# A change to a kernel

A Trainium2 kernel in raw Bass. Each change is traced through the code before it is run; then its result is given, and at the end why.

## The inputs

From the reference program:

~~~python
kernel_name = 'mk_perceiver_d2_seqx_r2_9d626f'
~~~

The reference program's inputs, by name, type and shape:

~~~text
x: float32 [8, 64, 512]
ctx_1024: float32 [8, 1601, 512]
mask_BxS2_bk0: bool [8, 1601]
L0_xattn_wq: float32 [512, 512]
L0_xattn_bq: float32 [512]
L0_xattn_wk: float32 [512, 512]
L0_xattn_bk: float32 [512]
L0_xattn_wv: float32 [512, 512]
L0_xattn_bv: float32 [512]
L0_xattn_wo: float32 [512, 512]
L0_xattn_bo: float32 [512]
L0_attn_Wq: float32 [16, 32, 32]
L0_attn_Wp: float32 [512, 512]
L0_attn_bp: float32 [512]
L0_ffn_gate_w: float32 [64, 512]
L0_ffn_gate_bias: float32 [64]
L0_ffn_Wg: float32 [64, 352, 512]
L0_ffn_Wu: float32 [64, 352, 512]
L0_ffn_Wd: float32 [64, 512, 352]
L0_ffn_Sg: float32 [704, 512]
L0_ffn_Su: float32 [704, 512]
L0_ffn_Sd: float32 [512, 704]
L1_xattn_Wq: float32 [512, 512]
L1_xattn_bq: float32 [512]
L1_xattn_Wkv: float32 [512, 1024]
L1_xattn_bkv: float32 [1024]
L1_xattn_Wo: float32 [512, 512]
L1_xattn_bo: float32 [512]
L1_attn_Wq: float32 [512, 512]
L1_attn_Wk: float32 [512, 512]
L1_attn_Wv: float32 [512, 512]
L1_attn_Wo: float32 [512, 512]
L1_attn_bo: float32 [512]
L1_ffn_rhs: float32 [512, 512]
~~~

## The kernel

This version passes the check below. Parts that the changes do not touch are left out, as marked.

~~~python
from contextlib import ExitStack
import numpy as np
import concourse.bass as bass
from concourse import mybir
F32 = mybir.dt.float32
F32R = mybir.dt.float32r
BF16 = mybir.dt.bfloat16
I32 = mybir.dt.int32
U32 = mybir.dt.uint32
U8 = mybir.dt.uint8
ALU = mybir.AluOpType
ACT = mybir.ActivationFunctionType
AX = mybir.AxisListType
RMAX = bass.bass_isa.ReduceOp.max
P = 128
B, S1, D, S2 = 8, 64, 512, 1601
T = B * S1
NT = T // P
NC = D // P
H, HD = 16, 32
NP = H // 2
E, I, TOPK, NG, TG = 64, 352, 8, 8, 4
# ... lines 23 to 29 left out
KC = [(0, 384), (384, 384), (768, 384), (1152, 449)]
KW = [384, 384, 384, 512]
KN = [384, 384, 384, 450]
# ... lines 33 to 39 left out
def perceiver(nc, a, out):
    acc = [nc.dram_tensor(f"moe_acc{i}", (T + P, D), F32, kind="Internal").ap() for i in range(2)]
    xrow = nc.dram_tensor("moe_rows", (T + P, D), F32, kind="Internal").ap()
    with ExitStack() as ctx:
        def sb(name, shape, dt=F32):
            return ctx.enter_context(nc.sbuf_tensor(name, shape, dt))
# ... lines 46 to 49 left out
        with nc.sbuf_tensor("qbd", [P, NC, B, P], F32) as qbd:
            pass
        qbd_r = sb("qbd_r", [P, NC, B, P], F32R)
# ... lines 53 to 55 left out
        bias_c = sb("bias_c", [P, 4, NC])
# ... lines 57 to 71 left out
        with nc.sbuf_tensor("R0", [P, 13400], F32) as R0:
# ... lines 73 to 75 left out
        with nc.sbuf_tensor("S", [P, S_N], F32) as S:
            pass
        S_r = sb("S_r", [P, S_N], F32R)
        R1 = S[:, 0:14200]
# ... lines 80 to 83 left out
        PS = ctx.enter_context(nc.psum_tensor("PS", [P, 8, 512], F32))
# ... lines 85 to 96 left out
        m = Arena(R1, 3 * P + D)
# ... lines 98 to 106 left out
        gu_at = [(flat4(qbd), flat4(qbd_r), 0), (R1, S_r, WGU1_AT)] + [(R0, R0_r, i * NC * 2 * I) for i in range(2)]
# ... lines 108 to 110 left out
        m.at = 2 * NC * 2 * I
# ... lines 112 to 127 left out
        m = Arena(R1)
# ... lines 129 to 144 left out
        idx8f = m.view(NT * 8)
        eq = m.view(NT, 8, E)
        sel = m.view(NT, E)
        slotm = m.view(NT, E)
        wsum = m.view(NT)
        wnorm = m.view(NT)
        wk = m.view(NT * 8)
        slk = m.view(NT * 8)
        sdiv = m.view(NT * 8)
        smod = m.view(NT * 8)
        tokv = m.view(NT * 8)
        cnt = m.view(E)
        ntile = m.view(E)
        cum = m.view(E)
        base = m.view(E)
        cmp64 = m.view(E)
        assert m.at <= H_EVEN, m.at
        m = Arena(R1, H_ODD)
        eqt = m.view(NT, 8, E)
        eqB = m.view(8, NCOL)
        assert m.at <= WGU1_AT, m.at
        oneA = [Arena(R1, H_ODD + i * 8 * P).view(8, P) for i in range(2)]
        twoB = [Arena(R1, 896 + i * 16 * NCOL).view(8, 2, NCOL) for i in range(2)]
        iotap = sb("iotap", [P, 1])
        pad_row = sb("pad_row", [P, 1])
        tok_id = sb("tok_id", [P, NT])
        idx_tab = sb("idx_tab", [P, NCOL], I32)
        w_tab = sb("w_tab", [P, NCOL])
        gcol = sb("gcol", [P, NBUF], I32)
        scol = sb("scol", [P, NBUF], I32)
        eot = sb("eot", [P, 2])
        eot_row = sb("eot_row", [1, P], I32)
        n_iter = sb("n_iter", [1, 1], I32)
        m = Arena(R0)
        vx = [m.view(KT_N, D // 2) for _ in range(2)]
        x_odd = Arena(R0, m.at).view(NT, D)
        sx = [m.view(S2) for _ in range(4)]
        assert m.at <= 13400, m.at
        def chunks(region, at):
            return [region[:, at + NC * k0:at + NC * (k0 + w)].rearrange("p (c k) -> p c k", c=NC)
                    for (k0, _), w in zip(KC, KW)]
# ... lines 186 to 194 stand in the diff
        pTx = [[S[:, 14200 + i * 4 * P:14200 + (i + 1) * 4 * P].rearrange("p (a b) -> p a b", a=4)
                for i in (2 * turn, 2 * turn + 1)] for turn in range(2)]
        mx4 = sb("mx4", [P, 2, 4])
        same_q = sb("same_q", [P, S1])
        own_head = sb("own_head", [P, 2, 2, HD])
        spread = sb("spread", [P, P])
        zsum = sb("zsum", [P, S1])
        nmx = sb("nmx", [P, 2])
        rsx = sb("rsx", [P, 2])
        rix = sb("rix", [P, 2])
        m = Arena(R0)
        rhs = m.view(NC, D)
        rabs = m.view(D)
        rscale = m.view(D)
        lscale = m.view(NT)
        linv = m.view(NT)
        assert m.at <= KT_N * D // 2
        rtmp = m.view(NC, D)
        lq = m.view(NC, T // 2).bitcast(BF16)
        m = Arena(R1, 3 * P + D + 4 * NC * T)
        xd = m.view(NT, D)
        rq = m.view(NC, D // 2).bitcast(BF16)
        assert m.at <= 2 * NC * SP
        ld_x = sem("ld_x"); ld_l0kv = [sem(f"ld_l0kv{c}") for c in range(NC)]; ld_vb0 = sem("ld_vb0"); ld_bo0 = sem("ld_bo0"); ld_l0v = sem("ld_l0v"); ld_l0q = sem("ld_l0q"); ld_l0o = sem("ld_l0o")
        ld_bias = sem("ld_bias"); ld_small = sem("ld_small"); ld_p = sem("ld_p"); ld_boa = sem("ld_boa")
        ld_gate = sem("ld_gate"); ld_sh = sem("ld_sh"); ld_l1q = sem("ld_l1q"); ld_l1o = sem("ld_l1o")
        ld_l1a = sem("ld_l1a"); ld_l1ao = sem("ld_l1ao"); ld_bo1 = sem("ld_bo1"); ld_boa1 = sem("ld_boa1")
        ld_rhs = sem("ld_rhs"); ld_wkv = sem("ld_wkv"); ld_vb1 = sem("ld_vb1")
        consts = sem("consts"); pool_seq = sem("pool_seq"); dve_seq = sem("dve_seq")
        mv_ready = sem("mv_ready"); rstd_ready = sem("rstd_ready"); xn_ready = sem("xn_ready"); xt_made = sem("xt_made"); xT_ready = sem("xT_ready")
        xb_ready = sem("xb_ready"); q_made = sem("q_made"); q_ready = sem("q_ready")
        k_made = sem("k_made"); k_ready = sem("k_ready"); v_made = sem("v_made"); v_ready = sem("v_ready")
        sc_made = sem("sc_made"); sm_ready = sem("sm_ready"); p_ready = sem("p_ready"); pn_ready = sem("pn_ready")
        pt_made = sem("pt_made"); pt_act = sem("pt_act"); pv_made = sem("pv_made")
        zt_ready = sem("zt_ready")
        pj_made = sem("pj_made"); x_ready = sem("x_ready")
        wbd_ready = sem("wbd_ready"); zpad_set = sem("zpad_set"); rix_ready = sem("rix_ready"); dve_x = sem("dve_x")
        dve_seq3 = sem("dve_seq3"); dve_seq4 = sem("dve_seq4"); pool_seq4 = sem("pool_seq4")
        ff_x = sem("ff_x"); ff_y = sem("ff_y")
        lg_made = sem("lg_made"); lg_exp = sem("lg_exp"); sel_ready = sem("sel_ready"); rank_made = sem("rank_made")
        ab_ready = sem("ab_ready"); tab_made = sem("tab_made"); eot_ready = sem("eot_ready")
# ... lines 236 to 245 left out
        w_hi = sem("w_hi"); w_lo = sem("w_lo"); hi_ready = sem("hi_ready"); lo_ready = sem("lo_ready"); lo0_ready = sem("lo0_ready")
        pads_set = sem("pads_set"); kx_made = sem("kx_made"); kh_ready = sem("kh_ready"); kl_ready = sem("kl_ready"); vx_made = sem("vx_made"); vx_ready = sem("vx_ready")
        q_taken = sem("q_taken"); qh_set = sem("qh_set"); ql_ready = sem("ql_ready"); sx_made = sem("sx_made"); sx_read = sem("sx_read"); sx_max = sem("sx_max")
# ... lines 249 to 261 left out
        def count(eng, value):
            return value if isinstance(value, int) else eng.snap(eng.to_reg(value))
        MV = [0, NT, 2 * NT, 3 * NT, 3 * NT + 1, 4 * NT + 1]
        tile = lambda t: slice(t * P, (t + 1) * P)
# ... lines 266 to 269 left out
        def ln_scale(dve, n, t):
            dve.wait_ge(rstd_ready, MV[n] + t + 1)
            nc.vector.tensor_scalar((xd if n >= 4 else xn)[:, t, :], x[:, t, :], mv[:, t, 0:1], rstd[:, t:t + 1],
                                    ALU.subtract, ALU.mult).then_inc(xn_ready, 1)
# ... lines 274 to 277 left out
        def out_bias(pool, n, t):
            pool.wait_ge(xn_ready, NT * n + t + 1)
            nc.gpsimd.tensor_tensor(x[:, t, :], x[:, t, :], bias_r[:, :], ALU.add).then_inc(xb_ready, 1)
# ... lines 281 to 283 left out
        def add_out_bias(pool, n):
            pool.wait_ge(xn_ready, NT * (n + 1))
            nc.gpsimd.tensor_tensor(x[:, :, :], x[:, :, :],
                                    bias_r[:, :].unsqueeze(1).to_broadcast([P, NT, D]), ALU.add).then_inc(xb_ready, 1)
# ... lines 288 to 309 left out
        def q_dve(dve, L, bias, bank=4):
            for dc in range(NC):
                dve.wait_ge(q_made, NC * L + dc + 1)
                src = PS[:, bank + dc, :].rearrange("p (b q) -> p b q", b=B)
                for h in range(2):
                    last = nc.vector.tensor_scalar(qbd[:, dc, :, h * S1:(h + 1) * S1], src, bias_c[:, bias, dc:dc + 1],
# ... lines 316 to 325 left out
        def heads_apart(src, t):
            src = src.rearrange("p c (b q) -> p c b q", b=2)
            for h in range(2):
                last = nc.vector.tensor_scalar(qbd[:, :, 2 * t:2 * t + 2, h * S1:(h + 1) * S1], src,
                                               halfmask[:, h:h + 1], None, ALU.mult)
            return last
        def scores_of(pe, k, t):
            if k:
                pe.wait_ge(sm_ready, k)
            for par in range(2):
                b = 2 * t + par
                for m in (0, 4, 1, 5, 2, 6, 3, 7):
                    r, dc = 64 * (m // 4), m % 4
                    c0 = (2 * dc + par) * S1
                    last = nc.tensor.matmul(PS[:, SC_B + m // 4, c0:c0 + S1],
                                            qbd[r:r + 64, dc, b, :], kT[r:r + 64, dc, b * S1:(b + 1) * S1],
# ... lines 342 to 353 left out
        def p_times_v(pe, k, t):
            pe.wait_ge(pt_act, k + 1)
            for g in range(4):
                for par in range(2):
                    r = slice(64 * par, 64 * par + 64)
# ... lines 359 to 387 left out
        def shifted(dve, link, k, masked):
# ... lines 389 to 393 left out
            if masked:
                link(nc.vector.tensor_tensor(sv, src, causal[:, :].unsqueeze(1).unsqueeze(1)
# ... lines 396 to 398 left out
            nc.vector.tensor_tensor(sv, src, mx.unsqueeze(3).to_broadcast([P, NP, 2, S1]),
                                    ALU.subtract).then_inc(sm_ready, 1)
        def normed(dve, link, k):
# ... lines 402 to 405 left out
            nc.vector.tensor_tensor(sv, sv, rinv[:, :].rearrange("p (a b) -> p a b", a=NP).unsqueeze(3)
                                    .to_broadcast([P, NP, 2, S1]), ALU.mult).then_inc(pn_ready, 1)
        def x_added(dve, k, t, biased):
            dve.wait_ge(pj_made, k + 1)
            dve.wait_ge(xb_ready, biased)
            nc.vector.tensor_tensor(x[:, t, :], x[:, t, :], PS[:, O_B, :], ALU.add).then_inc(x_ready, 1)
            dve.wait_ge(x_ready, k + 1)
        def first_sync(sp):
# ... lines 414 to 416 left out
            sp.dma_start(bias_c[:, :, :], a["bias_c"]).then_inc(ld_bias, 16)
# ... lines 418 to 432 left out
            sp.wait_ge(xb_ready, NT)
# ... lines 434 to 448 left out
        def first_pool(pool):
# ... lines 450 to 455 left out
            for h in range(2):
                r = slice(64 * h, 64 * h + 64)
                link(nc.gpsimd.affine_select(out=causal[r, :], in_=causal[r, :], compare_op=ALU.is_ge, fill=NEG,
                                             base=0, pattern=[[-1, S1]], channel_multiplier=1))
            for g in range(4):
                r = slice(32 * g, 32 * g + 32)
# ... lines 462 to 488 left out
            for g in range(4):
                r = slice(32 * g, 32 * g + 32)
# ... lines 491 to 701 left out
        def first_act(act):
            act.wait_ge(ld_bias, 16)
            for dc in range(NC):
                act.wait_ge(k_made, dc + 1)
                nc.scalar.activation(kT[:, dc, :], PS[:, dc, :], ACT.Identity,
                                     bias=bias_c[:, 1, dc:dc + 1]).then_inc(k_ready, 1)
# ... lines 708 to 787 left out
        def first_dve(dve):
# ... lines 789 to 797 left out
            def queries_b(L, t):
                if L == 0:
                    dve.wait_ge(q_made, t + 1)
                    dve.wait_ge(ld_bias, 16)
                    for dc in range(NC):
                        src = PS[:, Q_B, dc * P:(dc + 1) * P].rearrange("p (b q) -> p b q", b=2)
                        for h in range(2):
                            last = nc.vector.tensor_scalar(qbd[:, dc, 2 * t:2 * t + 2, h * S1:(h + 1) * S1], src,
                                                           bias_c[:, 0, dc:dc + 1], halfmask[:, h:h + 1],
# ... lines 807 to 893 left out
            link(nc.vector.tensor_tensor(choice, scores, gbias[:, :].unsqueeze(1).to_broadcast([P, NT, E]), ALU.add))
# ... lines 895 to 907 left out
            link(nc.vector.tensor_tensor(
                eqg, iota128[:, 0:NG].unsqueeze(1).unsqueeze(3).to_broadcast([P, NT, NG, TG]),
                gidxf[:, :, 0:TG].unsqueeze(2).to_broadcast([P, NT, NG, TG]), ALU.is_equal))
            link(nc.vector.tensor_reduce(gmask.rearrange("p (a b) -> p a b", a=NT), eqg, AX.X, ALU.max))
            link(nc.vector.tensor_tensor(
                tmp64.rearrange("p a (g k) -> p (a g) k", g=NG), choice.rearrange("p a (g k) -> p (a g) k", g=NG),
                gmask.unsqueeze(2).to_broadcast([P, NT * NG, 8]), ALU.mult))
# ... lines 915 to 923 left out
            link(nc.vector.tensor_tensor(eqf, iota128[:, 0:E].unsqueeze(1).to_broadcast([P, NT * 8, E]),
                                         idx8f.unsqueeze(2).to_broadcast([P, NT * 8, E]), ALU.is_equal))
# ... lines 926 to 933 left out
            link(nc.vector.tensor_tensor(tmp64, tmp64, wnorm.unsqueeze(2).to_broadcast([P, NT, E]), ALU.mult))
            link(nc.vector.tensor_tensor(eqt, eq, tmp64.unsqueeze(2).to_broadcast([P, NT, 8, E]), ALU.mult))
# ... lines 936 to 944 left out
            link(nc.vector.tensor_tensor(base, cum, ntile, ALU.subtract))
            link(nc.vector.tensor_scalar(base, base, float(P), None, ALU.mult))
            link(nc.vector.tensor_tensor(slotm, PS[:, 0, 0:NT * E].rearrange("p (a b) -> p a b", a=NT),
                                         base.unsqueeze(1).to_broadcast([P, NT, E]), ALU.add))
# ... lines 949 to 953 left out
            link(nc.vector.tensor_tensor(eqt, eq, slotm.unsqueeze(2).to_broadcast([P, NT, 8, E]), ALU.mult))
# ... lines 955 to 960 left out
            link(nc.vector.tensor_tensor(tokv.rearrange("p (a b) -> p a b", a=NT),
                                         tok_id[:, :].unsqueeze(2).to_broadcast([P, NT, 8]),
                                         smod.rearrange("p (a b) -> p a b", a=NT), ALU.subtract))
# ... lines 964 to 971 left out
            for t in range(NT):
                k8 = slice(8 * t, 8 * t + 8)
# ... lines 974 to 977 left out
                nc.vector.tensor_tensor(oneA[t % 2], iota128.unsqueeze(1).to_broadcast([P, 8, P]),
                                        smod[:, k8].unsqueeze(2).to_broadcast([P, 8, P]), ALU.is_equal)
                link(nc.vector.tensor_tensor(eqB, iota128[:, 0:NCOL].unsqueeze(1).to_broadcast([P, 8, NCOL]),
                                             sdiv[:, k8].unsqueeze(2).to_broadcast([P, 8, NCOL]), ALU.is_equal))
                nc.vector.tensor_tensor(twoB[t % 2][:, :, 0, :], eqB,
                                        tokv[:, k8].unsqueeze(2).to_broadcast([P, 8, NCOL]), ALU.mult)
                nc.vector.tensor_tensor(twoB[t % 2][:, :, 1, :], eqB,
                                        wk[:, k8].unsqueeze(2).to_broadcast([P, 8, NCOL]),
# ... lines 986 to 1006 left out
        def column(r, k):
            return slice(NBUF * r + k, NBUF * r + k + 1) if isinstance(r, int) else bass.ds(NBUF * r + k, 1)
        SEQ = ["v0 k0 T0 k1 s0 v1 T1 k2 s1 v2 P0 P1 T2 z0 k3 s2 v3 v4 T3 s3 v5 v6 P2 P3",
               "v7 k0 T0 k1 s0 v8 T1 k2 s1 v9 P0 P1 T2 z0 k3 s2 v10 v11 T3 s3 P2 P3",
               "k0 k1 T0 s0 k2 T1 s1 k3 P0 P1 T2 z0 s2 T3 v12 s3 P2 P3",
               "v0 v1 k0 v2 T0 k1 s0 v3 v4 T1 k2 s1 v5 v6 v7 P0 P1 T2 z0 k3 s2 v8 v9 v10 T3 s3 v11 v12 P2 P3"]
        PRE = ["k0 v0 v1 v2 k1 v3 v4 v5 v6 v7 v8 v9 v10 v11", "s0 k2 s1 k3 v12 s2 s3"]
# ... lines 1014 to 1022 left out
        plan = lambda b, dc: PRE_MADE if isinstance(b, int) and b < 0 else MADE[dc]
        group_of = lambda b, dc, w: AT[dc] + plan(b, dc).index(w)
        bank_of = lambda b, dc, w: 6 + group_of(b, dc, w) % 2
        chunk_of = lambda w: w[1] if w[0] == "k" else min(w[1] // 3, 3)
        key_half = lambda b, dc: 4 * b + dc + 1
        value_unit = lambda b, dc: 2 * b + (2 if dc == 3 else 1)
        def xattn_sync(sp):
            def load_ctx(b, bv):
                for c, (k0, n) in enumerate(KC):
                    sp.wait_ge(kx_made, 4 * (4 * b - 1) + c + 1)
                    if c == 3:
                        sp.wait_ge(vx_made, 2 * KT_N * b)
                    sp.dma_start(ctx_raw[c][:, :, 0:n],
                                 a["ctxT"][bv, :, :, k0:k0 + n].rearrange("e p c k -> (e p) c k")
                                 ).then_inc(ctx_ld[c], 16)
            sp.wait_ge(mask_set, 1)
            sp.dma_start(mask8[:, :], a["mask"][1:2, :].to_broadcast([P, S2])).then_inc(mask_ld, 16)
            load_ctx(1, slice(1, 2))
            for b in range(2, B):
                sp.wait_ge(ld_l1q, 16)
                sp.wait_ge(mask_set, b)
                sp.dma_start(mask8[:, :], a["mask"][b:b + 1, :].to_broadcast([P, S2])).then_inc(mask_ld, 16)
                load_ctx(b, slice(b, b + 1))
            sp.wait_ge(pvx_made, 4 * B - 2)
            sp.dma_start(rhs, a["l1_rhs"]).then_inc(ld_rhs, 16)
            sp.wait_ge(kx_made, 4 * 4 * B)
            for g in range(4):
                for odd in range(2):
                    r = slice(HD * (2 * odd + g // 2), HD * (2 * odd + g // 2 + 1))
                    sp.dma_start(slot[0][HD * g:HD * g + HD, odd::2, :], a["l1_wo"][r, g % 2::2, :]).then_inc(ld_l1o, 16)
            sp.dma_start(slot[1][:, :, :], a["l1a_wk"]).then_inc(ld_l1a, 16)
            sp.wait_ge(vx_made, KT_N * 2 * B)
            sp.dma_start(slot[3][:, :, :], a["l1a_wv"]).then_inc(ld_l1a, 16)
            sp.dma_start(slot[2][:, :, :], a["l1a_wq"]).then_inc(ld_l1a, 16)
            sp.wait_ge(xb_ready, 2 * NT + 1)
            sp.dma_start(bias_r[:, :], a["l1a_bo"].to_broadcast([P, D])).then_inc(ld_boa1, 16)
            sp.wait_ge(pj1_made, NT)
            sp.dma_start(slot[0][:, :, :], a["l1a_wo"]).then_inc(ld_l1ao, 16)
        def rest(lo, raw, hi, s, sem_in, n):
            nc.gpsimd.wait_ge(sem_in, n)
            nc.gpsimd.tensor_tensor(lo, raw, hi.bitcast(F32), ALU.subtract).then_inc(s, 1)
        def ctx_rest(b, c):
            n = KC[c][1]
            rest(ctx_lo[c][:, :, 0:n], ctx_raw[c][:, :, 0:n], ctx_hi[c][:, :, 0:n], lo_ready, hi_ready, 4 * b + c + 1)
        def xattn_pool(pool):
# ... lines 1068 to 1083 stand in the diff
            pool.wait_ge(q_ready, 2 * NC + 1)
            take_q(0, 0, 0)
            pool.wait_ge(q_ready, 2 * NC + 2)
# ... lines 1087 to 1092 stand in the diff
                take_q(0, dc, 0)
            for b in range(1, B):
                pool.wait_ge(q_ready, 3 * NC)
                pool.wait_ge(sx_made, 32 * b - 8)
# ... lines 1097 to 1102 stand in the diff
        def xattn_pe(pe):
            def group(b, dc, w):
                kind, i = w
                at, bank, made = group_of(b, dc, w), bank_of(b, dc, w), plan(b, dc)
                need = chunk_of(w)
                if dc == 3 and need > max([-1] + [chunk_of(v) for v in made[:made.index(w)]]):
                    if made is not PRE_MADE:
                        pe.wait_ge(lo_ready, 4 * b + need + 2)
                    elif need:
                        pe.wait_ge(lo0_ready, 2 * need)
                    else:
                        pe.wait_ge(lo_ready, 1)
                if not (made is PRE_MADE and made.index(w) < 2):
                    if made is PRE_MADE:
                        b2, dc2, (kind2, i2) = b, dc, made[made.index(w) - 2]
                    elif b == 0 and at < 2:
                        b2, dc2, (kind2, i2) = -1, 3, PRE_MADE[at - 2]
# ... lines 1120 to 1126 stand in the diff
                    n = KN[i]
                    f0 = (dc + 1) % 4 * P
                    for cc in range(NC):
                        for w3, x3 in ((wkv_hi, ctx_hi), (wkv_lo, ctx_hi), (wkv_hi, ctx_lo)):
                            last = nc.tensor.matmul(PS[:, bank, 0:n], w3[0][:, cc, f0:f0 + P],
                                                    x3[i][:, cc, 0:n],
                                                    start=(cc == 0 and w3 is wkv_hi and x3 is ctx_hi),
                                                    stop=(cc == NC - 1 and x3 is ctx_lo))
                    last.then_inc(kx_made, 1)
                else:
                    f0, k0 = (0 if dc == 3 else 256), i * P - KC[need][0]
                    for cc in range(NC):
                        for w3, x3 in ((wkv_hi, ctx_hi), (wkv_hi, ctx_lo), (wkv_lo, ctx_hi)):
                            last = nc.tensor.matmul(PS[:, bank, 0:256], x3[need][:, cc, k0:k0 + P],
                                                    w3[1][:, cc, f0:f0 + 256],
                                                    start=(cc == 0 and w3 is wkv_hi and x3 is ctx_hi),
                                                    stop=(cc == NC - 1 and w3 is wkv_lo))
                    last.then_inc(vx_made, 1)
            def score(b, dc, c):
# ... lines 1146 to 1162 stand in the diff
                else:
                    group(b, dc, w)
            def turn_p(b, dc, p, tg):
                u = 4 * b + dc
                if tg == 0:
                    pe.wait_ge(px_ready, 2 * u + p + 1)
                if u or tg:
                    pe.wait_ge(ptx_dve if p else ptx_act, 4 * u + tg)
                for i, kt in enumerate(KTS[tg]):
                    n = rows(kt)
                    last = nc.tensor.transpose(PS[0:n, 2 + p, i * P:(i + 1) * P],
                                               sx[2 * (dc % 2) + p][:, kt * P:kt * P + n], ident[:, :])
                last.then_inc(ptx_made, 1)
            def pv(b, dc, tg):
                u, hf = 4 * b + dc, dc // 2
                pe.wait_ge(ptx_act, 4 * u + tg + 1)
                pe.wait_ge(ptx_dve, 4 * u + tg + 1)
                if tg == 0:
                    pe.wait_ge(zx_ready, u + 1)
                    if dc % 2 == 0:
                        pe.wait_ge(vx_ready, KT_N * (2 * b + hf + 1) - hf)
                if tg == 3 and dc == 2:
                    pe.wait_ge(vx_ready, KT_N * (2 * b + hf + 1))
                for i, kt in enumerate(KTS[tg]):
                    n = rows(kt)
                    for g in range(4):
                        c0 = 128 * (dc % 2) + HD * g
                        last = nc.tensor.matmul(PS[HD * g:HD * g + HD, 4, 0:S1], vx[hf][0:n, kt, c0:c0 + HD],
                                                pTx[tg % 2][g // 2][0:n, i, S1 * (g % 2):S1 * (g % 2) + S1],
                                                start=(kt == 0), stop=(kt == KT_N - 1))
                if tg == 3:
                    last.then_inc(pvx_made, 1)
            def sums(b, dc):
                pe.wait_ge(spread_set, 4 * b + dc + 1)
                nc.tensor.matmul(PS[:, 5, 0:S1], spread[:, :], same_q[:, :], start=True, stop=True).then_inc(rx_made, 1)
            def unit(b, dc):
                for w in SEQ[dc]:
                    if w[0] == "T":
                        turn_p(b, dc, 0, w[1])
                        turn_p(b, dc, 1, w[1])
                    elif w[0] == "P":
                        pv(b, dc, w[1])
                    elif w[0] == "z":
                        sums(b, dc)
                    else:
                        token(b, dc, w)
            pe.wait_ge(w_lo, 2)
            for w in PRE[0]:
                token(-1, 3, w)
            xt_pe(pe, 3)
            pe.wait_ge(ld_l1q, 16)
            q_pe(pe, wq1, 3, 2, bank=2)
            pe.wait_ge(pads_set, 3)
            for w in PRE[1]:
                token(-1, 3, w)
            for b in range(B - 1):
                for dc in range(4):
                    unit(b, dc)
            for dc in range(3):
                unit(B - 1, dc)
            return turn_p, pv, sums
        def ctx_high(b, c):
            nc.scalar.wait_ge(ctx_ld[c], 16 * (b + 1))
            n = KC[c][1]
            nc.scalar.copy(ctx_hi[c][:, :, 0:n], ctx_raw[c][:, :, 0:n]).then_inc(hi_ready, 1)
        def xattn_act(act):
            def key_high(b, dc, c):
# ... lines 1230 to 1237 stand in the diff
            def ex(h, dc, p):
                act.wait_ge(sx_max, 2 * h + p + 1)
                v = sx[2 * (dc % 2) + p][:, 0:S2]
                nc.scalar.activation(v, v, ACT.Exp, scale=SC, bias=nmx[:, p:p + 1],
                                     accum_out=rsx[:, p:p + 1]).then_inc(px_ready, 1)
            def turned(u, tg):
                n, w = (P, 4 * P) if tg < 3 else (rows(KT_N - 1), P)
                act.wait_ge(ptx_made, 8 * u + 2 * tg + 1)
                nc.scalar.copy(pTx[tg % 2][0][0:n, :, :].rearrange("p a b -> p (a b)")[:, 0:w],
                               PS[0:n, 2, 0:w]).then_inc(ptx_act, 1)
            def unit(b, dc):
                u = 4 * b + dc
                fetch = dc >= 2 and b < B - 1
                for w in SEQ[dc]:
                    if w[0] == "T":
                        turned(u, w[1])
                    else:
                        token(b, dc, w)
                    if fetch and w in ([("T", 0)] if dc == 3 else [("T", 0), ("T", 1), ("T", 2)]):
                        ctx_high(b + 1, 3 if dc == 3 else w[1])
                for p in range(2):
                    ex(u + 1, dc + 1, p)
            ctx_high(0, 2)
            ctx_high(0, 3)
            for w in PRE[0]:
                token(-1, 3, w)
            xt_copy(act, nc.scalar.copy, 3, (0, 2))
            for w in PRE[1]:
                token(-1, 3, w)
            for p in range(2):
                ex(0, 0, p)
            for b in range(B - 1):
                for dc in range(4):
                    unit(b, dc)
            for dc in range(3):
                unit(B - 1, dc)
            return turned
        def xattn_dve(dve):
            link = Chain(dve, dve_seq3)
            seq = dve_x
            def v_out(b, dc, i):
                n, hf = rows(i), 0 if dc == 3 else 1
                dve.wait_ge(vx_made, KT_N * value_unit(b, dc) + i + 1)
                nc.vector.tensor_tensor(vx[hf][0:n, i, :], PS[0:n, bank_of(b, dc, ("v", i)), 0:256],
# ... lines 1282 to 1292 stand in the diff
                    made = count(dve, 8 * h + 2 * c + p + 1)
                    dve.wait_ge(ld_vb1, 16)
                    dve.wait_ge(sx_made, made)
                    nc.vector.tensor_tensor_reduce(out=sx[2 * ((dc + 1) % 2) + p][:, k0:k0 + n], in0=PS[:, p, 0:n],
                                                   in1=maskadd[:, k0:k0 + n], scale=1.0, scalar=-3e38, op0=ALU.add,
                                                   op1=ALU.max, accum_out=mx4[:, p, c:c + 1]).then_inc(sx_read, 1)
                if c == 3:
                    for p in range(2):
                        dve.wait_ge(sx_read, 8 * h + 7 + p)
                        nc.vector.tensor_reduce(nmx[:, p:p + 1], mx4[:, p, :], AX.X, ALU.max).then_inc(seq, 1)
                        dve.wait_ge(seq, 2 * h + p + 1)
                        nc.vector.tensor_scalar(nmx[:, p:p + 1], nmx[:, p:p + 1], -SC, None,
                                                ALU.mult).then_inc(sx_max, 1)
            def token(b, dc, w):
                {"k": key_low, "v": v_out, "s": masked}[w[0]](b, dc, w[1])
            def set_mask(b, c):
                k0, n = KC[c]
                dve.wait_ge(mask_ld, 16 * (b + 1))
                done, value = (mask_set, b + 1) if c == 3 else (mask_part, 3 * b + c + 1)
                nc.vector.tensor_scalar(maskadd[:, k0:k0 + n], mask8[:, k0:k0 + n], NEG, None,
                                        ALU.mult).then_inc(done, 1)
                dve.wait_ge(done, value)
            def divisors(u):
                dve.wait_ge(px_ready, 2 * u + 2)
                nc.vector.reciprocal(rix[:, :], rsx[:, :]).then_inc(rix_ready, 1)
                dve.wait_ge(rix_ready, u + 1)
                nc.vector.tensor_tensor(spread[:, :].rearrange("p (a m) -> p a m", a=2),
                                        own_head[:, :, :, :].rearrange("p a h d -> p a (h d)"),
                                        rix[:, :].unsqueeze(2).to_broadcast([P, 2, 2 * HD]),
                                        ALU.mult).then_inc(spread_set, 1)
            def turned(u, tg):
                n, w = (P, 4 * P) if tg < 3 else (rows(KT_N - 1), P)
                dve.wait_ge(ptx_made, 8 * u + 2 * tg + 2)
                nc.vector.tensor_copy(pTx[tg % 2][1][0:n, :, :].rearrange("p a b -> p (a b)")[:, 0:w],
                                      PS[0:n, 3, 0:w]).then_inc(ptx_dve, 1)
            def z_out(b, dc):
                u = 4 * b + dc
                dve.wait_ge(rx_made, u + 1)
                dve.wait_ge(pvx_made, u + 1)
                nc.vector.tensor_copy(zsum[:, :], PS[:, 5, 0:S1]).then_inc(zs_ready, 1)
                dve.wait_ge(zs_ready, u + 1)
# ... lines 1334 to 1347 left out
            def tokens(b):
                return slice(S1 * b, S1 * b + S1) if isinstance(b, int) else bass.ds(S1 * b, S1)
# ... lines 1350 to 1354 left out
            def first_rest(c, h):
                n, half = KC[c][1], slice(NC // 2 * h, NC // 2 * h + NC // 2)
                dve.wait_ge(hi_ready, c + 1)
                nc.vector.tensor_tensor(ctx_lo[c][:, half, 0:n], ctx_raw[c][:, half, 0:n],
                                        ctx_hi[c][:, half, 0:n].bitcast(F32), ALU.subtract).then_inc(lo0_ready, 1)
# ... lines 1360 to 1366 left out
            def scaled(t):
                nc.vector.tensor_scalar(xn[:, t, :], x[:, t, :], mv[:, t, 0:1], rstd[:, t:t + 1],
                                        ALU.subtract, ALU.mult).then_inc(xn_ready, 1)
# ... lines 1370 to 1413 left out
            for b in range(B - 1):
                for dc in range(4):
                    unit(b, dc)
            for dc in range(3):
                unit(B - 1, dc)
            return divisors, turned, z_out
        def last_sync(sp):
            for t in range(NT):
                sp.wait_ge(ff_x, t + 1)
                sp.dma_start(out[t * P:(t + 1) * P, :], x[:, t, :]).then_inc(out_done, 16)
            sp.wait_ge(out_done, 16 * NT)
        def last_pool(pool):
            pool.wait_ge(rabs_ready, 4)
            nc.gpsimd.partition_all_reduce(rscale, rabs, P, RMAX).then_inc(rmax_ready, 1)
            pool.wait_ge(ld_boa1, 16)
            for t in range(NT):
                ln_pow(pool, 4, t)
                out_bias(pool, 4, t)
            for t in range(NT):
                ln_pow(pool, 5, t)
        PROJ_B = (SC_B, SC_B + 1, SC_B, O_B)
        def last_pe(pe, turn_p, pv, sums):
            def turns(tg):
                for p in range(2):
                    turn_p(B - 1, 3, p, tg)
            def pv_pair(tg):
                for g in (tg, tg + 1):
                    pv(B - 1, 3, g)
            def project(t):
                if t == 0:
                    pe.wait_ge(ld_l1o, 128)
                    pe.wait_ge(sx_read, 8 * 4 * B)
                elif t == 2:
                    pe.wait_ge(xx_ready, 1)
                elif t == 3:
                    pe.wait_ge(v_ready, 2 * NT + 1)
                pe.wait_ge(zx_ready, 8 * t + 9)
                for jh in range(4):
                    last = nc.tensor.matmul(PS[:, PROJ_B[t], :], xnT[:, jh, tile(t)], slot[0][:, jh, :],
                                            start=(jh == 0), stop=(jh == 3))
                last.then_inc(pj1_made, 1)
            def rows_t(t):
                if t:
                    pe.wait_ge(xT_ready, 4 * NT + t)
# ... lines 1458 to 1464 stand in the diff
                if t:
                    pe.wait_ge(q_ready, 3 * NT + t)
                else:
                    pe.wait_ge(zs_ready, 4 * B)
                pe.wait_ge(ld_l1a, 48)
                features_of_tile(slot[2], t, Q_B).then_inc(q_made, 1)
            def keys(t):
                pe.wait_ge(xT_ready, 4 * NT + t + 1)
                pe.wait_ge(ld_l1a, 48)
                features_of_tile(slot[1], t, T_B).then_inc(k_made, 1)
            def values(t):
                if t == 1:
                    pe.wait_ge(xx_ready, NT)
                elif t:
                    pe.wait_ge(x_ready, 2 * NT + t - 1)
                for c in range(NC):
                    last = nc.tensor.matmul(PS[:, O_B, :], xnT[:, c, tile(t)], slot[3][:, c, :],
                                            start=(c == 0), stop=(c == NC - 1))
                last.then_inc(v_made, 1)
            def scores_t(t):
                if t == 0:
                    pe.wait_ge(xx_ready, 3)
                pe.wait_ge(q_ready, 3 * NT + t + 1)
                pe.wait_ge(k_ready, 2 * NT + t + 1)
                scores_of(pe, 2 * NT + t, t)
            def probs_t(t):
                if t == 0:
                    pe.wait_ge(ptx_act, 4 * 4 * B)
                    pe.wait_ge(ptx_dve, 4 * 4 * B)
                p_turned(pe, 2 * NT + t)
            def pv_t(t):
                if t == 0:
                    pe.wait_ge(zx_ready, 4 * B + 1)
                pe.wait_ge(v_ready, 2 * NT + t + 1)
                p_times_v(pe, 2 * NT + t, t)
            def out_t(t):
                pe.wait_ge(ld_l1ao, 16)
                pe.wait_ge(v_ready, 2 * NT + min(NT, t + 2))
                out_of(pe, 2 * NT + t, t, slot[0])
            def ints_t(t):
                pe.wait_ge(lq_made, t + 1)
# ... lines 1506 to 1523 left out
            sums(B - 1, 3)
# ... lines 1525 to 1530 left out
            keys(0)
# ... lines 1532 to 1536 left out
            keys(1)
# ... lines 1538 to 1543 left out
            keys(2)
# ... lines 1545 to 1548 left out
            keys(3)
# ... lines 1550 to 1572 left out
        def last_act(act, turned):
            def turns_c(tg):
                turned(4 * B - 1, tg)
# ... lines 1576 to 1626 left out
        def last_dve(dve, divisors, turned, z_out):
            link = Chain(dve, dve_seq4)
            def turns_c(tg):
                turned(4 * B - 1, tg)
            def project_out(t):
                dve.wait_ge(xb_ready, 2 * NT + 1)
# ... lines 1633 to 1659 left out
            def rhs_rounded(i):
                half = slice(NC // 2 * i, NC // 2 * i + NC // 2)
                link(nc.vector.tensor_scalar(rhs[:, half, :], rhs[:, half, :], ROUND, None, ALU.add))
            def rhs_integers(i):
                half = slice(NC // 2 * i, NC // 2 * i + NC // 2)
                nc.vector.tensor_scalar(rq[:, half, :], rhs[:, half, :], -ROUND, None, ALU.add).then_inc(rq_ready, 1)
            def integers(t):
                one = slice(t, t + 1)
# ... lines 1668 to 1685 left out
            divisors(4 * B - 1)
# ... lines 1687 to 1710 left out
            z_out(B - 1, 3)
# ... lines 1712 to 1747 left out
        def weights_high(r, k):
            i = NBUF * r + k
            nc.scalar.wait_ge(w_gu[k], 16 * (r + 1))
            if not (isinstance(r, int) and r == 0 and k < 2):
                nc.scalar.wait_ge(u_made, i - 1)
            for h in range(2):
                c = slice(GU_HALF * h, GU_HALF * h + GU_HALF)
                nc.scalar.copy(wgu_hi[k % 2][:, c, :, :], wgu[k][:, c, :, :]).then_inc(wh_ready, 1)
        def weights_low(r, k):
            i = NBUF * r + k
            for h in range(2):
                c = slice(GU_HALF * h, GU_HALF * h + GU_HALF)
                nc.vector.wait_ge(wh_ready, 2 * i + h + 1)
                nc.vector.tensor_tensor(wgu_lo[k][:, c, :, :], wgu[k][:, c, :, :],
                                        wgu_hi[k % 2][:, c, :, :].bitcast(F32), ALU.subtract).then_inc(wl_ready, 1)
        with nc.Block() as block:
            @block.sync
            def _(sp):
                def load(r, k):
# ... lines 1767 to 1769 left out
                    if not isinstance(r, int):
# ... lines 1771 to 1775 left out
                    if not isinstance(r, int):
# ... lines 1777 to 1809 left out
            def _(pool):
                def gather(r, k):
# ... lines 1812 to 1814 left out
                    if not (isinstance(r, int) and r == 0):
# ... lines 1816 to 1823 left out
                def scatter(r, k):
# ... lines 1825 to 1827 left out
                    if not (isinstance(r, int) and r == 0 and k < 2):
# ... lines 1829 to 1858 left out
            def _(pe):
                def after_first(r, k):
                    return not (isinstance(r, int) and r == 0 and k == 0)
# ... lines 1862 to 1868 left out
                def gate_up(r, k, gu):
# ... lines 1870 to 1877 left out
                    hi, lo = (xgT_hi[k % 2], wgu_hi[k % 2]), (xgT_lo[k % 2], wgu_lo[k])
                    for c in range(NC):
                        for x3, w3 in ((hi[0], hi[1]), (hi[0], lo[1]), (lo[0], hi[1])):
                            last = nc.tensor.matmul(PS[:, gu, 0:I], x3[:, c, :], w3[:, c, gu, :],
                                                    start=(c == 0 and x3 is hi[0] and w3 is hi[1]),
                                                    stop=(c == NC - 1 and x3 is lo[0]))
# ... lines 1884 to 1902 left out
                def step(r, k, more=True):
                    before = tile_before(r, k) if after_first(r, k) else None
                    gate_up(r, k, 0)
                    if before is not None:
# ... lines 1907 to 1910 left out
                    if before is not None:
# ... lines 1912 to 1928 left out
            def _(act):
                def rows_high(r, k):
                    i = NBUF * r + k
                    act.wait_ge(xg_made, i + 1)
                    if not (isinstance(r, int) and r == 0 and k < 2):
                        act.wait_ge(u_made, i - 1)
                    nc.scalar.copy(xgT_hi[k % 2].rearrange("p a b -> p (a b)"), PS[:, 4, :]).then_inc(xg_ready, 1)
                def silu(r, k):
                    i = NBUF * r + k
                    act.wait_ge(g_made, i + 1)
                    if not (isinstance(i, int) and i == 0):
                        act.wait_ge(h_ready, i)
                    nc.scalar.activation(act_g, PS[:, 0, 0:I], ACT.Silu).then_inc(silu_ready, 1)
                def rows_out_copy(r, k):
                    i = NBUF * r + k
                    if isinstance(i, int) and i == 0:
                        act.wait_ge(acc_out, 16 * (NT + 3))
                    act.wait_ge(y_made, i + 1)
                    if not (isinstance(r, int) and r == 0):
# ... lines 1948 to 1956 left out
                def step(r, k, final=False):
# ... lines 1958 to 1962 left out
                    if not (isinstance(r, int) and r == 0 and k == 0):
# ... lines 1964 to 1989 left out
            def _(dve):
                def mul(r, k):
# ... lines 1992 to 1994 left out
                    if not (isinstance(i, int) and i == 0):
                        dve.wait_ge(ht_made, i)
                    nc.vector.tensor_tensor(hid, act_g, PS[:, 1, 0:I], ALU.mult).then_inc(h_ready, 1)
                def rows_low(r, k):
                    dve.wait_ge(xg_ready, NBUF * r + k + 1)
                    nc.vector.tensor_tensor(xgT_lo[k % 2].rearrange("p a b -> p (a b)"), PS[:, 4, :],
                                            xgT_hi[k % 2].rearrange("p a b -> p (a b)").bitcast(F32),
                                            ALU.subtract).then_inc(xl_ready, 1)
                def hidden_copy(r, k):
                    i = NBUF * r + k
                    dve.wait_ge(ht_made, i + 1)
                    if not (isinstance(i, int) and i == 0):
# ... lines 2007 to 2012 left out
                def step(r, k, final=False):
                    if not (isinstance(r, int) and r == 0 and k == 0):
# ... lines 2015 to 2038 left out
def kernel(**inputs):
# ... lines 2040 to 2050 left out
    laid = {
        "x": g["x"].reshape(NT, P, D).transpose(1, 0, 2),
        "ctx0": ctxT[:, :, :S1].reshape(B, NC, P, S1).transpose(2, 1, 0, 3).reshape(P, NC, T),
        "ctxT": ctxT.reshape(B, NC, P, S2).transpose(0, 2, 1, 3),
# ... lines 2055 to 2058 left out
        "bias_c": _np.stack([col(g["L0_xattn_bq"]), col(g["L0_xattn_bk"]), col(g["L1_xattn_bq"]),
# ... lines 2060 to 2083 left out
    return r.results[0]["out_0"].reshape(B, S1, D)
~~~

## The check

Each version is built for the chip and then run in the instruction-level simulator with its race detector on. The run must end, and the outputs must be finite and agree with the reference within bounds. A version can fail by a data race, a semaphore race, a deadlock, NaN or inf, wrong values, a read of memory that it has not written, or a refusal by the build. The simulator fills memory that was never written with NaN and refuses most reads of bytes that still belong to an earlier tile.

## Change 1, to the kernel above

~~~diff
--- before.py
+++ after.py
@@ -186,9 +186,10 @@
         SP = KT_N * P
         ctx_raw, ctx_lo, ctx_hi = chunks(R1, 0), chunks(S_r, 0), chunks(S_r, NC * SP)
         assert WGU1_AT >= NC * (SP + KC[3][0]) and WGU1_AT + NC * 2 * I <= 14200
-        qraw, qzero = (R1[:, 2 * NC * SP + i * P:2 * NC * SP + (i + 1) * P] for i in range(2))
-        kh = [[sb(f"kh{i}{half}", [P, KN[3]], F32R) for half in "hl"] for i in range(2)]
-        qb = [[sb(f"qb{i}{half}", [P, P], F32R) for half in "hl"] for i in range(2)]
+        qraw, qzero = (R1[:, 2 * NC * SP + 2 * i * P:2 * NC * SP + 2 * (i + 1) * P].rearrange("p (a m) -> p a m", a=2)
+                       for i in range(2))
+        keys = [[sb(f"keys{i}{p}", [P, KN[3]], F32R) for p in range(2)] for i in range(2)]
+        qb = [[sb(f"qb{i}{half}", [P, 2, P], F32R) for half in "hl"] for i in range(2)]
         wkv_hi, wkv_lo = ([square(S_r, slot_at(i), NC) for i in ii] for ii in ((0, 2), (1, 3)))
         m = Arena(R0, 13400 - NC * D)
         wq1 = m.view(NC, D)
@@ -1068,16 +1069,18 @@
             for v in (ctx_hi[3], ctx_lo[3]):
                 nc.gpsimd.tensor_copy(v[:, :, KC[3][1]:], ident[:, P - (KW[3] - KC[3][1]):].unsqueeze(1)
                                       .to_broadcast([P, NC, KW[3] - KC[3][1]])).then_inc(pads_set, 1)
-            nc.gpsimd.memset(qzero[:, :], 0.0).then_inc(pads_set, 1)
+            nc.gpsimd.memset(qzero[:, :, :], 0.0).then_inc(pads_set, 1)
             ln_pool(pool, 3)
             def take_q(b, dc, bv):
                 hi, lo = qb[dc % 2]
-                nc.gpsimd.tensor_copy(qraw[:, :].unsqueeze(1) if not isinstance(bv, int) else qraw[:, :],
-                                      qbd[:, dc, bv, :]).then_inc(q_taken, 1)
-                pool.wait_ge(q_taken, 4 * b + dc + 1)
-                nc.gpsimd.tensor_tensor(hi[:, :], qraw[:, :], qzero[:, :], ALU.add).then_inc(qh_set, 1)
+                for i in range(4):
+                    p, half = i // 2, i % 2
+                    nc.gpsimd.tensor_copy(qraw[64 * half:64 * half + 64, p, :],
+                                          qbd[64 * p:64 * p + 64, dc, bv, :]).then_inc(q_taken, 1)
+                    pool.wait_ge(q_taken, 4 * (4 * b + dc) + i + 1)
+                nc.gpsimd.tensor_tensor(hi[:, :, :], qraw[:, :, :], qzero[:, :, :], ALU.add).then_inc(qh_set, 1)
                 pool.wait_ge(qh_set, 4 * b + dc + 1)
-                nc.gpsimd.tensor_tensor(lo[:, :], qraw[:, :], hi[:, :].bitcast(F32),
+                nc.gpsimd.tensor_tensor(lo[:, :, :], qraw[:, :, :], hi[:, :, :].bitcast(F32),
                                         ALU.subtract).then_inc(ql_ready, 1)
                 pool.wait_ge(ql_ready, 4 * b + dc + 1)
             pool.wait_ge(pads_set, 3)
@@ -1087,6 +1090,7 @@
             take_q(0, 1, 0)
             pool.wait_ge(ld_bo1, 16)
             add_out_bias(pool, 3)
+            pool.wait_ge(xb_ready, 2 * NT + 1)
             for dc in (2, 3):
                 pool.wait_ge(q_ready, 2 * NC + dc + 1)
                 pool.wait_ge(sx_made, 8 * (dc - 1))
@@ -1097,6 +1101,7 @@
                 take_q(b, 0, b)
                 for c in range(4):
                     ctx_rest(b, c)
+                pool.wait_ge(lo_ready, 4 * b + 1)
                 for dc in (1, 2, 3):
                     pool.wait_ge(sx_made, 32 * b + 8 * (dc - 1))
                     take_q(b, dc, b)
@@ -1120,7 +1125,7 @@
                     else:
                         b2, (dc2, (kind2, i2)) = b if at >= 2 else b - 1, GROUPS[at - 2]
                     if kind2 == "k":
-                        pe.wait_ge(kl_ready, 4 * key_half(b2, dc2) + i2 + 1)
+                        pe.wait_ge(kl_ready, 8 * key_half(b2, dc2) + 2 * i2 + 2)
                     else:
                         pe.wait_ge(vx_ready, KT_N * value_unit(b2, dc2) + i2 + 1)
                 if kind == "k":
@@ -1146,17 +1151,14 @@
                 h, n = key_half(b, dc), KN[c]
                 if c == 0:
                     pe.wait_ge(ql_ready, h + 1)
-                pe.wait_ge(kl_ready, 4 * h + c + 1)
-                if not (isinstance(b, int) and b < 0 and c == 0):
-                    pe.wait_ge(sx_read, 8 * h + 2 * c)
-                (qh, ql), (kh_, kl_) = qb[(dc + 1) % 2], kh[c % 2]
-                for q3, k3 in ((qh, kh_), (qh, kl_), (ql, kh_)):
-                    for p in range(2):
-                        r = 64 * p
-                        last = nc.tensor.matmul(PS[:, p, 0:n], q3[r:r + 64, :], k3[r:r + 64, 0:n],
-                                                start=(q3 is qh and k3 is kh_), stop=(q3 is ql))
-                        if q3 is ql:
-                            last.then_inc(sx_made, 1)
+                for p in range(2):
+                    pe.wait_ge(kl_ready, 8 * h + 2 * c + p + 1)
+                    if h or c:
+                        pe.wait_ge(sx_read, 8 * h + 2 * c + p - 1)
+                    for half in range(2):
+                        last = nc.tensor.matmul(PS[:, p, 0:n], qb[(dc + 1) % 2][half][:, p, :], keys[c % 2][p][:, 0:n],
+                                                start=(half == 0), stop=(half == 1))
+                    last.then_inc(sx_made, 1)
             def token(b, dc, w):
                 if w[0] == "s":
                     score(b, dc, w[1])
@@ -1230,8 +1232,10 @@
                 h, n = key_half(b, dc), KN[c]
                 act.wait_ge(kx_made, 4 * h + c + 1)
                 f = (dc + 1) % 4
-                nc.scalar.activation(kh[c % 2][0][:, 0:n], PS[:, bank_of(b, dc, ("k", c)), 0:n], ACT.Identity,
-                                     bias=bias_c[:, 3, f:f + 1]).then_inc(kh_ready, 1)
+                for p in range(2):
+                    r = slice(64 * p, 64 * p + 64)
+                    nc.scalar.activation(keys[c % 2][p][r, 0:n], PS[r, bank_of(b, dc, ("k", c)), 0:n], ACT.Identity,
+                                         bias=bias_c[r, 3, f:f + 1]).then_inc(kh_ready, 1)
             def token(b, dc, w):
                 if w[0] == "k":
                     key_high(b, dc, w[1])
@@ -1282,11 +1286,13 @@
                                         vbias[0:n, hf * 256:hf * 256 + 256], ALU.add).then_inc(vx_ready, 1)
             def key_low(b, dc, c):
                 n, f = KN[c], (dc + 1) % 4
-                hi, lo = kh[c % 2]
-                dve.wait_ge(kh_ready, 4 * key_half(b, dc) + c + 1)
-                nc.vector.scalar_tensor_tensor(out=lo[:, 0:n], in0=PS[:, bank_of(b, dc, ("k", c)), 0:n],
-                                               scalar=bias_c[:, 3, f:f + 1], in1=hi[:, 0:n].bitcast(F32),
-                                               op0=ALU.add, op1=ALU.subtract).then_inc(kl_ready, 1)
+                for p in range(2):
+                    r, other = slice(64 * p, 64 * p + 64), slice(64 - 64 * p, 128 - 64 * p)
+                    k = keys[c % 2][p]
+                    dve.wait_ge(kh_ready, 8 * key_half(b, dc) + 2 * c + p + 1)
+                    nc.vector.scalar_tensor_tensor(out=k[other, 0:n], in0=PS[r, bank_of(b, dc, ("k", c)), 0:n],
+                                                   scalar=bias_c[r, 3, f:f + 1], in1=k[r, 0:n].bitcast(F32),
+                                                   op0=ALU.add, op1=ALU.subtract).then_inc(kl_ready, 1)
             def masked(b, dc, c):
                 h, (k0, n) = key_half(b, dc), KC[c]
                 for p in range(2):
@@ -1458,7 +1464,7 @@
                     pe.wait_ge(k_ready, 2 * NT + t)
                 else:
                     pe.wait_ge(vx_ready, KT_N * 2 * B)
-                    pe.wait_ge(kl_ready, 4 * 4 * B)
+                    pe.wait_ge(kl_ready, 8 * 4 * B)
                 rows_turned(pe, 4, t, T_B)
             def queries(t):
                 pe.wait_ge(xT_ready, 4 * NT + t + 1)
~~~

### Trace

1. Hunks in order.
 - Layout: `qraw` and `qzero` become [P,2,128] views. `kh` becomes `keys[i][p]`, and `qb` becomes [P,2,P].
 - Pool `take_q`: four half-partition copies, `q_taken` four per call. Added Pool waits on `xb_ready` and `lo_ready`.
 - PE `group`: the `kl_ready` count is rescaled.
 - PE `score`: two matmuls per `p`, contracting 128 rows, into banks 0 and 1.
 - ACT `key_high`: two half activations, `kh_ready` two per chunk.
 - DVE `key_low`: two half instructions that write the opposite half.
 - `last_pe`: final `kl_ready` count of 256.

2. Layout. KT_N = 13, so SP = 1664 and 2*NC*SP = 13312. `qraw` is 13312..13568 and `qzero` is 13568..13824. `ctx_hi` ends at 13312, R1 ends at 14200 and `pTx` begins there. Does the newly covered 13568..13824 meet a late MoE reader? The second weight buffer starts between 11264 and 11384. Its second channel half starts at 12672 to 12792 and ends by 14200, so it held the old `qzero` at 13440 as well as the new range. The memset takes the same place in the Pool stream, after the `ctx_hi[3]` pads. The entry wait itself is not printed, but the same weight reads have to be over for old and new bytes.

3. Space. `keys` has four buffers of 1800 B, as `kh` had. `qb` grows from 4*512 to 4*1024 B, which is 2048 B per partition more. S_N and several tensors are left out, so the total cannot be formed.

4. Arithmetic. For p=0, rows 0..63 of `keys[..][0]` hold hi and rows 64..127 hold lo. For p=1 it is reversed. `qraw[64*half:..., p, :]` is `qbd[64*p:...]` for both halves, so both row halves carry the same query rows. Matmul half=0 gives qh·kh + qh·kl. Half=1 gives ql·kh + ql·kl. That is the old sum plus the tiny ql·kl term. Both row blocks hold the same 64 features in the same order, so nothing is misaligned. Flags are start on half 0 and stop on half 1, one group at a time in each bank.

5. `take_q` waits. Call (0,0): copies reach `q_taken` 1,2,3,4, with waits 1..4. Call (0,1): waits 5..8. Call (7,3): 4*31+4 = 128. Two of the copies move data between partition halves, so other Q7 cores could be involved. The Trainium skill's GPSIMD page warns that consecutive Pool instructions are no barrier between cores. The wait after every copy, plus those on `qh_set` and `ql_ready`, covers both the read of `qraw` and its next overwrite.

6. Is `qb[dc%2]` overwritten while PE reads it? Its last reader is score h = 4b+dc-2, finished at `sx_made` 8*(4b+dc-1). For b=3, dc=2 that is 104, and the code waits 32*3+8 = 104. For dc=0 it waits 32b-8. `sx_made` still rises by 2 per chunk and 8 per h, so these hold.

7. Added Pool waits. `xb_ready` 2*NT+1 = 9 is produced by the `add_out_bias` just above; SP waits on the same number. `lo_ready`: one increment is due at the prologue (PE waits `lo_ready, 1`, then `lo0_ready` for the other chunks), then four per b≥1. After batch b it is 4b+1: 5 at b=1 and 29 at b=7. Both wait only for work already issued, so neither closes a cycle.

8. `kl_ready` and `kh_ready`. h=0,c=0: ACT raises `kh_ready` to 1 and 2, and DVE waits 1 and 2. h=5,c=2: waits 45 and 46. Last h=31,c=3: 255 and 256. PE scores wait 8h+2c+p+1, and a bank reuse in `group` waits 8h+2*i2+2, which is both halves. The final 8*4*B = 256 matches, since h covers 0..31.

9. Are `keys[c%2][p]` overwritten early? ACT waits for `kx_made` of chunk c. In every SEQ row and in PRE, k2 follows s0 and k3 follows s1, while the next unit's k0 and k1 follow s3. MATMULs complete in program order, so the reads by score c-2 are over. DVE writes the other half only after `kh_ready`, which follows that same `kx_made`. DVE's own earlier reads of hi are covered, because PE waited on `kl_ready` before that score.

10. PSUM banks 6 and 7. After the first ACT half, DVE p=0 may read partitions 0..63 while ACT p=1 reads 64..127 of the same bank. Is that a collision? The Trainium skill's PSUM page says different quadrants of one bank may be accessed together, measured clean. The four 32-partition quadrants split 0,1 against 2,3. DVE p=1 waits for ACT p=1. No overlap remains.

11. Score banks. Chunk c, p=0 needs the previous read of bank 0: read number 8h+2c-1, which is the wait. p=1 needs 8h+2c, also the wait. For h=1,c=0 these are 7 and 8. At h=0,c=0 nothing is waited for, as before; that score follows `q_pe` in the PE stream. DVE waits 8h+2c+p+1 on `sx_made`, unchanged and matched by `last.then_inc`.

12. Operand rules. In `key_low`, in0 is PSUM, while in1 and the scalar are SBUF on the same start partition, so the differing-start refusal does not apply. There is only one SBUF tensor input, so the DVE hang condition is absent. The output starts at the opposite half, 0 or 64. The held-instruction rules treat input and output quadrants separately, and nothing stated forbids a shift. The Pool copy is SBUF to SBUF, with [64,128] on both sides. n is 384 or 450, within a bank and fully written up to KN. `qb` slices `[:, p, :]` are contiguous, with all 128 rows written.

13. Names. `def keys(t)` is local to `last_pe`; `score` in `xattn_pe` closes over the outer `keys`. Printed lines show no other use of `kh`. `if h or c` is safe because these loops are Python ranges and the prologue's h is 0.

14. Forecast. No printed line breaks an order or a count. The riskiest new access is DVE's half read beside ACT's other half in one bank, closed by the quadrant split and by `dve.wait_ge(kh_ready, 8 * key_half(b, dc) + 2 * c + p + 1)`. What remains is the unseen SBUF total and acceptance of partition-shifted outputs. The version should pass.

Verdict before the run: it passes the check (chance of passing: 82 in 100).

### Result

The version passed the check. It also gave the right result on a Trainium2 chip.

## Why change 1 passed

A near version failed with a data race:

~~~text
RaceCondition: Serialization hazard (Pool instruction with Q7 core 4 writing SBUF partitions 64-79 then Pool instruction with Q7 core 0 writing SBUF partitions 64-79): the earlier instruction is Pool instruction #329 and engine Pool is only synchronized with Pool instructions through #328 when the current instruction issues; two Q7 cores both reading, or both writing, the same 16 SBUF partitions at the same time can corrupt data and hang the Pool engine (seen on trn2 hardware). Make the Pool engine wait for the earlier instruction's completion before it issues the current one.
Earlier instruction:
[cut]
~~~

From that version to this one:

~~~diff
--- before.py
+++ after.py
@@ -1074,9 +1074,9 @@
             def take_q(b, dc, bv):
                 hi, lo = qb[dc % 2]
-                for p in range(2):
-                    for half in range(2):
-                        nc.gpsimd.tensor_copy(qraw[64 * half:64 * half + 64, p, :],
-                                              qbd[64 * p:64 * p + 64, dc, bv, :]).then_inc(q_taken, 1)
-                pool.wait_ge(q_taken, 4 * (4 * b + dc + 1))
+                for i in range(4):
+                    p, half = i // 2, i % 2
+                    nc.gpsimd.tensor_copy(qraw[64 * half:64 * half + 64, p, :],
+                                          qbd[64 * p:64 * p + 64, dc, bv, :]).then_inc(q_taken, 1)
+                    pool.wait_ge(q_taken, 4 * (4 * b + dc) + i + 1)
                 nc.gpsimd.tensor_tensor(hi[:, :, :], qraw[:, :, :], qzero[:, :, :], ALU.add).then_inc(qh_set, 1)
                 pool.wait_ge(qh_set, 4 * b + dc + 1)
@@ -1091,4 +1091,5 @@
             pool.wait_ge(ld_bo1, 16)
             add_out_bias(pool, 3)
+            pool.wait_ge(xb_ready, 2 * NT + 1)
             for dc in (2, 3):
                 pool.wait_ge(q_ready, 2 * NC + dc + 1)
@@ -1101,4 +1102,5 @@
                 for c in range(4):
                     ctx_rest(b, c)
+                pool.wait_ge(lo_ready, 4 * b + 1)
                 for dc in (1, 2, 3):
                     pool.wait_ge(sx_made, 32 * b + 8 * (dc - 1))
~~~

The easiest place to break was the Pool queue around the new half-partition copies in `take_q`. For p=0, half=1 the copy reads `qbd` rows 0 to 63 and writes `qraw` rows 64 to 127, so its input and output start at different partitions. By the message, Q7 core 4 writes partitions 64-79 in one Pool instruction and core 0 writes them in a later one. The cores therefore follow an operand's start, and a 64-row operand starting at 64 is served from core 0, while a full-height one gives those rows to core 4.

The near version waited on `q_taken` only after all four copies. That was enough for this hazard: each copy spans 64 rows from 0 or 64, so every 16-partition group falls to the same core in all four, and the wait stood before the full-height add. What it lacked was a wait between `add_out_bias` or the last `ctx_rest` and the next `take_q`. The named pair, full height first and half copy second, is likely one of those two places.

This version waits after the bias add with `xb_ready, 2 * NT + 1` and after `ctx_rest` with `lo_ready, 4 * b + 1`, which separates those pairs. It also waits after every copy with `pool.wait_ge(q_taken, 4 * (4 * b + dc) + i + 1)`, which is stricter than this hazard needs. The waits on `q_taken`, `qh_set` and `ql_ready` cover the instructions inside `take_q`. The rule comes from the message; the GPSIMD page states the missing barrier between cores.

The trace in hindsight. The forecast was right. Step 5 cites the missing barrier between Q7 cores and relies on the wait after each copy, but the reported pair does not lie between two copies. It argued from data in `qraw`, not from two cores on the same partitions. Step 7 recounts correctly (9; 5 at b=1; 29 at b=7) but treats the two added waits only as possible deadlocks and misses what they protect, so the riskiest access named in step 14 was not the one the near version failed on.

Step 12 leaves the Pool copy at "SBUF to SBUF" and does not ask which Q7 core serves its shifted rows. The pass settles the open doubts on total space and shifted outputs. Steps 2 and 3 rested partly on left-out lines.

To carry over. When Pool instructions with different start partitions or heights are put next to each other, check that a completion wait separates each such pair wherever their 16-partition groups meet under different Q7 cores, even if they share no buffer.
